# A change to a kernel

A Trainium2 kernel in raw Bass. Each change is traced through the code before it is run; then its result is given, and at the end why.

## The inputs

From the reference program:

~~~python
kernel_name = 'mk_decoder_postln_d2_seqx_r4_19e76b'
~~~

The reference program's inputs, by name, type and shape:

~~~text
x: float32 [4, 512, 512]
fside_BxS2xS2_0: float32 [4, 512, 512]
ctx_1024: float32 [4, 512, 256]
L0_attn_in_proj_w: float32 [2048, 512]
L0_attn_conv_w: float32 [1024, 4]
L0_attn_conv_b: float32 [1024]
L0_attn_x_proj_w: float32 [160, 1024]
L0_attn_dt_proj_w: float32 [1024, 128]
L0_attn_dt_proj_b: float32 [1024]
L0_attn_A_log: float32 [1024, 16]
L0_attn_D: float32 [1024]
L0_attn_out_proj_w: float32 [512, 1024]
L0_ffn_w_gate: float32 [2048, 512]
L0_ffn_w_up: float32 [2048, 512]
L0_ffn_w_down: float32 [512, 2048]
L1_attn_mu_x: float32 [512]
L1_attn_Wx1: float32 [512, 160]
L1_attn_Wx2: float32 [5, 32, 512]
L1_attn_Wr: float32 [512, 256]
L1_attn_Ww1: float32 [512, 64]
L1_attn_Ww2: float32 [64, 256]
L1_attn_bw: float32 [256]
L1_attn_Wk: float32 [512, 256]
L1_attn_Wv: float32 [512, 512]
L1_attn_Wg: float32 [512, 512]
L1_attn_bonus: float32 [32, 8]
L1_attn_gn_w: float32 [16]
L1_attn_gn_b: float32 [16]
L1_attn_Wo: float32 [512, 512]
L1_xattn_in_proj_w: float32 [512, 256]
L1_xattn_conv_w: float32 [512, 1, 4]
L1_xattn_conv_b: float32 [512]
L1_xattn_x_proj_w: float32 [48, 512]
L1_xattn_dt_proj_w: float32 [512, 16]
L1_xattn_dt_proj_b: float32 [512]
L1_xattn_A_log: float32 [512, 16]
L1_xattn_D: float32 [512]
L1_ffn_Wr: float32 [512, 8]
L1_ffn_Wg: float32 [8, 512, 352]
L1_ffn_Wu: float32 [8, 512, 352]
L1_ffn_Wd: float32 [8, 352, 512]
L1_ffn_Sg: float32 [512, 1408]
L1_ffn_Su: float32 [512, 1408]
L1_ffn_Sd: float32 [1408, 512]
L1_ffn_Wsg: float32 [512, 1]
~~~

## The kernel

This version passes the check below. Parts that the changes do not touch are left out, as marked.

~~~python
from contextlib import ExitStack, contextmanager
from itertools import zip_longest
import concourse.bass as bass
from concourse import mybir
F32 = mybir.dt.float32
BF16 = mybir.dt.bfloat16
ALU = mybir.AluOpType
ACT = mybir.ActivationFunctionType
AX = mybir.AxisListType
P = 128
T = 512
HT = T // 2
KM = 4
# ... lines 14 to 16 left out
SLOT = 1536
RING = 3
SPLIT_RING = 4
# ... lines 20 to 24 left out
J1, KI1, TR1 = 4, 2, 16
FFN_TILES = 16
NEXP, FEXP = 8, 352
MOE_TILES = 33
# ... lines 29 to 38 left out
    return range(max(end - CHUNK, 0), end)
def down_pieces(tiles):
    return KM * (chunk_of(tiles, tiles - 1) + 1)
def hidden_slots(tiles):
    return tiles + -(-(down_pieces(tiles) - tiles + lag(tiles)) // 3)
def down_place(tiles, p):
    first = tiles - lag(tiles)
    if p < first:
        return p + lag(tiles), 2 * KM * P
    return tiles + (p - first) // 3, (p - first) % 3 * KM * P
W_FFN = 0
W_MIX = W_FFN + hidden_slots(FFN_TILES)
W_PROJ = W_MIX + 8
W_WO = W_PROJ + 6
W_PREP0 = W_WO + 2
# ... lines 54 to 59 stand in the diff
                  ("cw1", 4 * J1), ("cb1", J1), ("dtb1", J1), ("d1", J1), ("alog1", NST * J1),
                  ("mu", KM), ("bw", 2), ("bonus", 2), ("gnw", KM), ("gnb", KM),
                  ("wr", KM * 9), ("rank", NEXP), ("pick", 2 * GRP)):
    PARAMS[_name] = (_at, _n)
    _at += _n
NPARAM = _at
def expert_pieces(tile):
    cuts, pieces = {0, P}, []
    for p in range(0, P, 32):
        if (tile * P + p) % FEXP == 0:
            cuts.add(p)
    cuts = sorted(cuts)
    for a, b in zip(cuts, cuts[1:]):
        e = (tile * P + a) // FEXP
        if a == 32:
# ... lines 75 to 85 left out
def expert_tiles(e):
    return range(e * FEXP // P, -(-(e + 1) * FEXP // P)) if e < NEXP else range(ROUTED, MOE_TILES)
class WeightStream:
    def __init__(self, source, ring, landed, used, order):
        self.source, self.ring, self.landed, self.used = source, ring, landed, used
        self.order = order
        self.at = {slot: n for n, slot in enumerate(order)}
        self.issued = 0
        self.owed = 0
    def number(self, slot):
        if slot in self.at:
            return self.at[slot]
        return sum(s < slot for s in self.order)
    def load_until(self, sp, slot, ahead, last):
        while self.issued < min(self.number(slot) + ahead, self.number(last)):
# ... lines 101 to 107 stand in the diff
        pe.wait_ge(self.landed[n % RING], 16 * (n // RING + 1))
        return self.ring[:, n % RING, :, :]
    def done(self, slots=1):
        self.owed += slots
    def tell(self, product):
        if self.owed:
            product.then_inc(self.used, self.owed)
            self.owed = 0
class WeightSplitter:
    SEMAPHORES = [f"landed{i}" for i in range(SPLIT_RING)] + [f"stored{i}" for i in range(SPLIT_RING)] + ["high", "low_dve", "low_pool", "low_act", "rest"]
    def __init__(self, source, split, whole, parts, slots, pool_share, banks=None):
# ... lines 119 to 129 stand in the diff
        if self.by_pe(n):
            engine.wait_ge(self.low_act, sum(self.by_pe(i) for i in range(n + 1)))
        elif self.by_pool(n):
            engine.wait_ge(self.low_pool, sum(self.by_pool(i) for i in range(n + 1)))
        else:
            engine.wait_ge(self.low_dve, sum(not self.by_pe(i) and not self.by_pool(i) for i in range(n + 1)))
    def rest_part(self, pe, n, ident, minus):
        before = sum(self.by_pe(i) for i in range(n))
# ... lines 138 to 171 stand in the diff
def high(x):
    flat = x.bitcast(BF16)
    if len(x.shape) == 3:
        return flat.rearrange("p k (t two) -> p k t two", two=2)[:, :, :, 1]
    return flat.rearrange("p (t two) -> p t two", two=2)[:, :, 1]
def low(engine, out, x):
    return engine.tensor_tensor(out, x, high(x), ALU.subtract)
def halves(region):
    return region.bitcast(BF16)
def product(k, pe, out, w, at, m, x_hi, x_lo, start, stop, rows=P, tell=False):
    rows = rows if isinstance(rows, slice) else slice(0, rows)
    w_hi, w_lo = w[rows, 0, at:at + m], w[rows, 1, at:at + m]
    mm = pe.matmul(out, w_hi, x_hi, start=start, stop=False)
    if tell:
# ... lines 186 to 188 left out
def stream_block(k, sp, slots_end, last=NSLOTS):
    k.w.load_until(sp, slots_end, RING - 1, last)
class ScanInputs:
    def __init__(self, k, which, source, banks, slots, dt_banks=None, row_banks=None):
        self.k, self.which, self.source, self.banks, self.slots = k, which, source, banks, slots
        self.dt_banks = dt_banks or banks
        self.row_banks = row_banks or banks
        self.J, self.TR = ((J0, TR0), (J1, TR1))[which]
# ... lines 197 to 199 left out
        self.ts, self.ts_lo = k.bc[0:self.TR, 7168:7168 + T], halves(k.hh[0][0:self.TR, 0:T // 2])
# ... lines 201 to 207 left out
    def bank(self, n):
        return self.k.ps[:, self.banks[n % 2], :]
# ... lines 210 to 215 left out
    def part(self, i):
        return slice(i * self.half, (i + 1) * self.half)
    def first_tap(self, act, j):
        if j >= 3:
            act.wait_ge(self.xs, j - 2)
        act.activation(self.v(j), self.source(j), ACT.Identity, bias=self.cb[:, j:j + 1],
# ... lines 222 to 225 left out
    def take_low(self, act):
        act.wait_ge(self.ts_mm, 1)
        act.activation(self.ts, self.bank(0)[0:self.TR, :], ACT.Copy).then_inc(self.ts_in, 1)
        act.wait_ge(self.bcs_mm, 1)
        act.activation(self.k.scan_rows, self.bank(1), ACT.Copy).then_inc(self.bcs_in, 1)
# ... lines 231 to 233 left out
    def exponential(self, act, i):
        act.wait_ge(self.absd, (i + 1) * self.half)
        act.activation(self.dt[:, self.part(i), :], self.dt[:, self.part(i), :], ACT.Exp, scale=-1.0).then_inc(self.spexp, 1)
    def logarithm(self, act, i):
        act.wait_ge(self.spexp, i + 1)
        act.activation(self.dt[:, self.part(i), :], self.dt[:, self.part(i), :], ACT.Ln, bias=1.0).then_inc(self.spln, 1)
    def act_row(self, act, r):
        act.wait_ge(self.row_mm, r + 1)
        act.activation(self.row(r), self.row_bank(r), ACT.Copy, scale=16.0).then_inc(self.row_in, 1)
    def other_taps(self, dve, j):
        v, x = self.v(j), self.source(j)
# ... lines 245 to 260 left out
    def total(self, dve, i):
        part = self.part(i)
        dve.wait_ge(self.spln, i + 1)
        dve.wait_ge(self.zread, (i + 1) * self.half)
        dve.tensor_tensor(self.dt[:, part, :], self.dt[:, part, :], self.dtx[:, part, :], ALU.add).then_inc(self.dtsum, 1)
        if self.which == 1:
            dve.wait_ge(self.dtsum, i + 1)
            dve.tensor_tensor(self.dtx[:, part, :], self.dt[:, part, :], self.y[:, part, :], ALU.mult)
# ... lines 269 to 275 left out
    def weights(self, pe, name):
        return self.k.w.wait(pe, self.slots[name])
    def low_product(self, pe, c):
# ... lines 279 to 284 left out
        for out, at, m, done in ((self.bank(0)[0:self.TR, :], n * width, self.TR, self.ts_mm),
                                 (self.bank(1), n * width + self.TR, P, self.bcs_mm)):
            mm = product(k, pe, out, wt, at, m, high(self.y[:, c, :]), self.ylo[:, c, :], c == 0, c == self.J - 1, tell=(at == n * width))
# ... lines 288 to 291 left out
    def dt_product(self, pe, j):
        k = self.k
        wt = self.weights(pe, "dt")
        at = 0 if self.which == 0 else self.J * (self.TR + P)
# ... lines 296 to 301 left out
        product(k, pe, self.dt_bank(j), wt, at + j * P, P, high(self.ts), self.ts_lo, True, True, rows=self.TR,
                tell=(j == 0)).then_inc(self.dtp, 1)
        if j == self.J - 1:
            k.w.done()
    def spread_row(self, pe, r):
        count = len(self.row_banks)
        if r == 0:
            pe.wait_ge(self.spread, 1)
            pe.wait_ge(self.bcs_in, 1)
        if r < count:
            taken = [j + 1 for j in range(self.J) if self.dt_banks[j % len(self.dt_banks)] == self.row_banks[r]]
            if taken:
                pe.wait_ge(self.zread, taken[-1])
        if r >= count:
            pe.wait_ge(self.row_in, r + 1 - count)
# ... lines 317 to 330 stand in the diff
                wt = k.w.wait(pe, slot + j // 3)
                if j >= 4:
                    pe.wait_ge(copied, j - 3)
                for c in range(KM):
                    if j == 0:
                        pe.wait_ge(xsplit, c + 1)
                    mm = product(k, pe, k.ps[:, j % 4, :], wt, ((j % 3) * KM + c) * P, P, high(k.first_x[:, c, :]),
                                 k.first_x_lo[:, c, :], c == 0, c == KM - 1, tell=(c == 0))
                mm.then_inc(proj, 1)
                if j % 3 == 2 or j == J0 - 1:
                    k.w.done()
            for j in range(J0):
                s.low_product(pe, j)
            for j in range(J0):
                s.dt_product(pe, j)
            for r in range(2 * GRP):
                s.spread_row(pe, r)
        @blk.scalar
        def _(act):
            for j in range(J0):
                act.wait_ge(proj, j + 1)
                act.activation(k.projected[:, j, :], k.ps[:, j % 4, :], ACT.Copy).then_inc(copied, 1)
                act.wait_ge(copied, j + 1)
# ... lines 354 to 363 stand in the diff
                s.logarithm(act, i)
# ... lines 365 to 372 stand in the diff
                low(dve, k.first_x_lo[:, c, :], k.first_x[:, c, :]).then_inc(xsplit, 1)
            for j in range(J0):
                s.other_taps(dve, j)
            s.split_low(dve)
            for j in range(J0):
                s.positive(dve, j)
            for r in range(2 * GRP):
                s.dve_row(dve, r)
            for i in range(2):
                s.total(dve, i)
def second_preparation(nc, k, slot, last, sources, store=None):
    with ExitStack() as ctx:
        def sem(name):
            return k.sem(f"second_{name}")
        xsplit, proj, copied, gproj, gated, gsplit, mgate, msplit = [
            sem(n) for n in ("xsplit", "proj", "copied", "gproj", "gated", "gsplit", "mgate", "msplit")]
        ctx_in, res_in, weights_in, stored = [sem(n) for n in ("ctx_in", "res_in", "weights_in", "stored")]
# ... lines 390 to 394 left out
        if store is not None:
            norm = LayerNorm(k, "ln5", k.xc, k.xr, [k.ps[:, 6 + h, 0:HT] for h in range(2)], [k.ps[:, 6 + h, HT:T] for h in range(2)], True)
        gates_in = k.dt0
        ym_lo = halves(k.held[:, 0:4, :].rearrange("p j t -> p (j t)")).rearrange("p (j t) -> p j t", t=T)
        rlo = halves(k.held[:, 4:6, :].rearrange("p j t -> p (j t)")).rearrange("p (j t) -> p j t", t=T)
# ... lines 400 to 405 left out
        def _(sp):
# ... lines 407 to 409 left out
            k.w.load_until(sp, slot, RING - 1, last)
            sp.dma_start(residual, x_src).then_inc(res_in, 16)
            sp.dma_start(k.guw, weights_src).then_inc(weights_in, 16)
            stream_block(k, sp, NSLOTS, last)
            sp.wait_ge(weights_in, 16)
            sp.wait_ge(res_in, 16)
            if norm:
                sp.wait_ge(norm.out, 4)
                sp.dma_start(store, k.xr[:]).then_inc(stored, 16)
                sp.wait_ge(stored, 16)
        @blk.tensor
        def _(pe):
            def project(j):
                wt = k.w.wait(pe, slot)
# ... lines 424 to 431 left out
            def gate(j):
                wt = k.w.wait(pe, W_PROJ + 3 + j // 3)
# ... lines 434 to 473 left out
            for c in range(0 if here else 3, J1):
# ... lines 475 to 479 left out
            for j in range(J1):
# ... lines 481 to 496 left out
        def _(act):
            def copy_x(j):
                act.wait_ge(proj, j + 1)
                act.activation(s.source(j), k.ps[:, 4 + j % 2, :], ACT.Copy).then_inc(copied, 1)
# ... lines 501 to 526 left out
            for j in range(J1):
# ... lines 528 to 540 left out
        def _(pool):
# ... lines 542 to 545 left out
            if here:
                for j in range(J1):
# ... lines 548 to 561 left out
        def _(dve):
# ... lines 563 to 595 left out
            for j in range(J1):
# ... lines 597 to 604 left out
def hidden_and_scan(nc, k, tag, tiles, slot, which, gated, last, splitter=None, early=()):
    J = None if which is None else (J0, J1)[which]
# ... lines 607 to 609 left out
    pieces = down_pieces(tiles) if tiles else 0
# ... lines 611 to 613 left out
    with ExitStack() as ctx:
        def sem(name):
            return k.sem(f"{tag}_{name}")
        if splitter:
            splitter.begin([sem(n) for n in splitter.SEMAPHORES])
        def split_now(step, lag=0):
            if not splitter or step >= blocks:
                return []
            count = len(splitter.slots)
            first, end = [at * (count + 2) // blocks for at in (step, step + 1)]
            return [n - lag for n in range(first, end) if 0 <= n - lag < count]
        gate_mm, up_mm, th, silu, hid, weighted = [sem(n) for n in ("gate_mm", "up_mm", "th", "silu", "hid", "weighted")]
        hidlo, xsplit, down, taken = [sem(n) for n in ("hidlo", "xsplit", "down", "taken")]
        dt_mm, dtx_mm, decay, others = [sem(n) for n in ("dt_mm", "dtx_mm", "decay", "others")]
# ... lines 628 to 662 left out
        def _(sp):
            stream_block(k, sp, slot + (hidden_slots(tiles) if tiles else 0), last)
            if splitter:
                splitter.move(sp)
        @blk.tensor
        def _(pe):
            def spread_dt(s):
                if s >= 1:
                    pe.wait_ge(decay, s)
                at = slice(32 * (s % 4), 32 * (s % 4) + 32)
                pe.matmul(dt_bank, k.headmean[at, :], dt[at, s // 4, :], start=True, stop=True).then_inc(dt_mm, 1)
            def spread_dtx(s):
                if s >= 1:
                    pe.wait_ge(inp, s)
                at = slice(32 * (s % 4), 32 * (s % 4) + 32)
                if which == 0:
                    if s // 4 + 1 > made:
                        pe.wait_ge(dtx_in, s // 4 + 1 - made)
                    source = k.dtx_now[at, s // 4 % 2, :]
                else:
                    source = dtx[at, s // 4, :]
                pe.matmul(dtx_bank, k.headmean[at, :], source, start=True, stop=True).then_inc(dtx_mm, 1)
# ... lines 685 to 693 left out
            def gate(jt):
                wt = k.w.wait(pe, slot + jt)
                if jt >= 2:
                    pe.wait_ge(silu, jt - 1)
                for c in range(KM):
                    mm = product(k, pe, gate_bank(jt), wt, c * P, P, high(k.xr[:, c, :]), xlo[:, c, :], c == 0, c == KM - 1,
                                 tell=(c == 0))
                mm.then_inc(gate_mm, 1)
            def up(jt):
                wt = k.w.wait(pe, slot + jt)
                if jt >= 2:
                    pe.wait_ge(hid, jt - 1)
                for c in range(KM):
                    mm = product(k, pe, up_bank(jt), wt, (KM + c) * P, P, high(k.xr[:, c, :]), xlo[:, c, :], c == 0, c == KM - 1)
                mm.then_inc(up_mm, 1)
            def down_piece(p):
                at_slot, at = down_place(tiles, p)
                wt = k.w.wait(pe, slot + at_slot)
# ... lines 712 to 715 left out
                for r, j in enumerate(chunk):
                    j %= HELD
                    mm = product(k, pe, down_bank(p), wt, at + r * P, P, high(held[:, j, :]), held_lo[j], r == 0, r == len(chunk) - 1,
                                 tell=(r == 0))
                mm.then_inc(down, 1)
                if at_slot >= tiles and (p == pieces - 1 or down_place(tiles, p + 1)[0] != at_slot):
                    k.w.done()
            def spread_weights(jt):
                q = 32 * ((jt + 3) % 4)
                for a, b, e in new_weights(jt):
# ... lines 726 to 729 left out
                    pe.matmul(weight_bank(e)[a:b, :], k.ident[q:q + 32, q + e:q + e + 1].broadcast_to([32, b - a]),
# ... lines 731 to 748 left out
            for step in range(steps):
# ... lines 750 to 758 left out
                for n in split_now(step, 1):
                    if splitter.by_pe(n):
                        splitter.rest_part(pe, n, k.ident, k.minus)
# ... lines 762 to 768 left out
        def _(act):
# ... lines 770 to 776 left out
            def decays(s):
                def exponential(n, source):
                    return act.activation(k.da[s % 2][:, n, 1:T], source, ACT.Exp, scale=rate[:, GRP * s + n:GRP * s + n + 1])
                if carried:
# ... lines 781 to 784 left out
                    a.then_inc(others, 1)
                    act.wait_ge(others, s + 1)
# ... lines 787 to 806 left out
            for step in range(steps):
# ... lines 808 to 813 left out
                if early and step == blocks - 1:
                    act.wait_ge(dtx_mm, blocks)
                    for dst, src in early:
                        act.dma_start(dst, src).then_inc(early_in, 16)
                for n, late in zip_longest(split_now(step), split_now(step, 2)):
                    if late is not None and splitter.by_pe(late):
                        splitter.take_rest(act, late)
                    if n is not None:
                        splitter.high_part(act, n)
            if early:
                act.wait_ge(early_in, 16 * len(early))
        @blk.vector
        def _(dve):
# ... lines 827 to 860 left out
            def low_part(jt):
                dve.wait_ge(weighted if gated else hid, jt + 1)
                low(dve, held_lo[jt % HELD], held[:, jt % HELD, :]).then_inc(hidlo, 1)
            def take_down(p):
                m = p % KM
                dve.wait_ge(down, p + 1)
                if p < KM:
                    dve.tensor_copy(k.xc[:, m, :], down_bank(p)).then_inc(taken, 1)
                else:
                    dve.wait_ge(taken, p + 1 - KM)
                    dve.tensor_tensor(k.xc[:, m, :], k.xc[:, m, :], down_bank(p), ALU.add).then_inc(taken, 1)
            if which == 0 and not made:
                inputs_of(0)
            if tiles and not gated:
                for c in range(KM):
                    low(dve, xlo[:, c, :], k.xr[:, c, :]).then_inc(xsplit, 1)
            if blocks:
                inputs(0)
            for step in range(steps):
                if step < blocks:
                    scan(step)
                    for n in split_now(step, 1):
                        if not splitter.by_pe(n):
                            splitter.low_part(dve, n)
# ... lines 885 to 896 left out
                if step < tiles:
                    low_part(step)
                if carried and step == 1:
                    half = slice(J // 2, J)
# ... lines 901 to 908 left out
class LayerNorm:
    def __init__(self, k, tag, parts, residual, mean_bank, var_bank, shared=False):
        self.shared = shared
        self.k, self.parts, self.residual, self.mean_bank, self.var_bank = k, parts, residual, mean_bank, var_bank
# ... lines 913 to 915 left out
    def half(self, region, h, pair):
        return region[:, 2 * pair:2 * pair + 2, h * HT:(h + 1) * HT]
    def over(self, row):
        return row[:, None, :].broadcast_to([P, 2, HT])
    def means(self, pe):
        k = self.k
        for h in range(2):
            for c in range(KM):
                pe.wait_ge(self.res, 2 * h + c // 2 + 1)
                mm = pe.matmul(self.mean_bank[h], k.meanmat[:], k.xc[:, c, h * HT:(h + 1) * HT], start=(c == 0), stop=(c == KM - 1))
# ... lines 926 to 928 left out
    def variances(self, pe):
        k = self.k
        for h in range(2):
            for c in range(KM):
                pe.wait_ge(self.sq, 2 * h + (2 if self.shared else c // 2 + 1))
                mm = pe.matmul(self.var_bank[h], k.meanmat[:], k.xr[:, c, h * HT:(h + 1) * HT], start=(c == 0), stop=(c == KM - 1))
            mm.then_inc(self.var, 1)
    def squares(self, act):
        k = self.k
        for h in range(2):
            for pair in range(2):
                act.wait_ge(self.cent, 2 * h + pair + 1)
                act.activation(self.half(k.xr, h, pair), self.half(k.xc, h, pair), ACT.Square).then_inc(self.sq, 1)
# ... lines 942 to 951 left out
    def sums(self, dve):
        for h in range(2):
            for pair in range(2):
                dve.tensor_tensor(self.half(self.k.xc, h, pair), self.half(self.parts, h, pair), self.half(self.residual, h, pair),
                                  ALU.add).then_inc(self.res, 1)
    def centred(self, dve):
        xc = self.k.xc
        for h in range(2):
            dve.wait_ge(self.mean, h + 1)
            for pair in range(2):
                dve.tensor_tensor(self.half(xc, h, pair), self.half(xc, h, pair), self.over(self.mean_bank[h]),
                                  ALU.subtract).then_inc(self.cent, 1)
    def scaled(self, dve):
        k = self.k
        for h in range(2):
            dve.wait_ge(self.rs, h + 1)
            for pair in range(2):
                dve.tensor_tensor(self.half(k.xr, h, pair), self.half(k.xc, h, pair), self.over(self.factor[h]),
                                  ALU.mult).then_inc(self.out, 1)
def layer_norm(nc, k, tag, parts, slots_end, last, store=None, load=None, ranges=(), residual=None):
    with ExitStack() as ctx:
        stored, loaded, ranged = [k.sem(f"{tag}_{n}") for n in ("stored", "loaded", "ranged")]
        norm = LayerNorm(k, tag, parts, k.xr if residual is None else residual, [k.ps[:, 4 + h, 0:HT] for h in range(2)],
# ... lines 975 to 977 left out
        def _(sp):
# ... lines 979 to 983 left out
            if store is not None:
                sp.wait_ge(norm.out, 4)
                sp.dma_start(store, k.xr[:]).then_inc(stored, 16)
                sp.wait_ge(stored, 16)
# ... lines 988 to 1002 left out
def quant_linear(nc, k, tag, kt, xt, wt, w_range, hidden, slots_end, last):
    with ExitStack() as ctx:
        def sem(name):
            return k.sem(f"{tag}_{name}")
# ... lines 1007 to 1076 left out
        def _(act):
# ... lines 1078 to 1081 left out
            for c in range(kt):
                act.activation(ws[:, c, :], wt[:, c, :], ACT.Copy, scale=col(4)[:, c:c + 1]).then_inc(smooth_w, 1)
            for s in range(2):
                for c in range(kt):
                    act.wait_ge(back, s * kt + c + 1)
                    act.activation(qT[:, s, c, :], psb[:, 4 * s + c, 0:T], ACT.Copy).then_inc(copied, 1)
            act.wait_ge(scale_bc, 1)
            act.activation(k.row[:], k.ps[:, 4, :], ACT.Copy).then_inc(bc_copied, 1)
# ... lines 1090 to 1118 left out
def mix_inputs(nc, k, slot, last):
    with ExitStack() as ctx:
# ... lines 1121 to 1126 left out
        def _(dve):
            dve.tensor_scalar(k.delta[:, :, 0:1], k.xr[:, :, 0:1], -1.0, None, ALU.mult).then_inc(dl, 1)
            for c in range(KM + 1):
                if c < KM:
                    dve.tensor_tensor(k.delta[:, c, 1:T], k.xr[:, c, 0:T - 1], k.xr[:, c, 1:T], ALU.subtract).then_inc(dl, 1)
                if c >= 1:
                    dve.wait_ge(dl, c + 1)
                    dve.scalar_tensor_tensor(out=k.mx[0][:, c - 1, :], in0=k.delta[:, c - 1, :], scalar=k.mu[:, c - 1:c],
                                             in1=k.xr[:, c - 1, :], op0=ALU.mult, op1=ALU.add).then_inc(mixed, 1)
# ... lines 1136 to 1144 left out
        def _(pe):
            wt = k.w.wait(pe, slot)
# ... lines 1147 to 1159 left out
def mix_projections(nc, k, slot, last, next_x=None):
    with ExitStack() as ctx:
# ... lines 1162 to 1164 left out
        FIRST = {0: 0, 1: 2, 2: 5, 3: 7, 4: 11}
# ... lines 1166 to 1173 left out
        def _(pe):
# ... lines 1175 to 1178 left out
            slots = (slot, slot + 1, slot + 2, slot + 3, slot + 5)
            def mixes(i):
                wt = k.w.wait(pe, slots[i])
                q = 32 * (i % 4)
                for f in range(KM):
                    if i >= 1:
                        pe.wait_ge(mult, (i - 1) * KM + f + 1)
                    product(k, pe, k.ps[:, f, :], wt, f * P, P, high(k.zrow(i)), k.zrow_lo(i), True, True,
                            rows=slice(q, q + 32)).then_inc(mus, 1)
            mixes(0)
            for i in range(5):
                if i + 1 < 5 and i != 3:
                    mixes(i + 1)
                wt = k.w.wait(pe, slots[i])
                pe.wait_ge(msplit, KM * (i + 1))
                m, m_lo = k.mx[i % 2], k.mx_lo[i % 2]
                if i == 1:
                    bank = free_bank(2)
# ... lines 1197 to 1206 left out
                for o in range(2 if i in (0, 2) else 4):
                    if o == 2:
                        wt = k.w.wait(pe, slots[i] + 1)
                        if i == 3:
                            mixes(4)
                    at = 512 + (o % 2) * KM * P if o < 2 else (o - 2) * KM * P
                    bank = free_bank(FIRST[i] + o)
# ... lines 1214 to 1233 left out
        def _(pool):
            for i in range(5):
                for f in range(KM):
                    pool.wait_ge(mult, i * KM + f + 1)
                    pool.tensor_tensor(k.mx[i % 2][:, f, :], k.mx[i % 2][:, f, :], k.xr[:, f, :], ALU.add).then_inc(added, 1)
# ... lines 1239 to 1243 left out
        def _(act):
            dst = [k.rr[:, 0, :], k.rr[:, 1, :], None, k.ew[:, 0, :], k.ew[:, 1, :], k.kk[:, 0, :], k.kk[:, 1, :]]
            dst += [k.vv[:, o, :] for o in range(4)]
            for n in range(15):
                act.wait_ge(outp, n + 1)
                bank = k.ps[:, 4 + n % 4, :]
                if n == 2:
                    act.activation(k.lowrank[:], bank[0:64, :], ACT.Tanh).then_inc(lowr, 1)
                    act.wait_ge(lowr, 1)
                    act.activation(k.junk[:, 0:1], k.eps[:, 0:1], ACT.Copy).then_inc(taken, 1)
                elif n in (3, 4):
                    act.activation(dst[n], bank, ACT.Exp, bias=k.bw[:, n - 3:n - 2]).then_inc(taken, 1)
                elif n < 11:
                    act.activation(dst[n], bank, ACT.Copy).then_inc(taken, 1)
                else:
                    act.activation(k.gg[:, n - 11, :], bank, ACT.Silu).then_inc(taken, 1)
def mix_scan(nc, k, ahead, last):
    with ExitStack() as ctx:
# ... lines 1262 to 1265 left out
        stored = [k.sem(f"mixs_stored{i}") for i in range(4)]
        blk = ctx.enter_context(nc.Block())
        G = 8
        kvb = [k.bc[:, at:at + 2048] for at in (0, 2048, 6144)]
        NB = len(kvb)
        def read_states(engine, g, a, b):
            quartet = lambda region: region.rearrange("p (v t) -> p v t", v=4)[:, a:b, :]
            return engine.tensor_tensor(quartet(kvb[g % NB]), quartet(k.hh[g % 2][:, 0:2048]),
# ... lines 1274 to 1283 left out
        def _(sp):
            stream_block(k, sp, W_WO, last)
        @blk.scalar
        def _(act):
# ... lines 1288 to 1291 left out
            if ahead:
                for n in range(J0):
                    act.wait_ge(proj, n + 1)
                    act.activation(k.projected[:, n, :], project_bank(n), ACT.Copy).then_inc(taken, 1)
                for j in range(J0):
                    act.wait_ge(proj, J0 + j + 1)
                    if j >= 4:
                        act.wait_ge(stored[j % 4], 16)
                    act.activation(staged(j), project_bank(J0 + j), ACT.Silu).then_inc(taken, 1)
                    act.wait_ge(taken, J0 + j + 1)
                    act.dma_start(k.gates_dram[:, j, :], staged(j)).then_inc(stored[j % 4], 16)
                for i in range(4):
                    act.wait_ge(stored[i], 32)
# ... lines 1305 to 1351 left out
        def _(pe):
            def spread(g):
# ... lines 1354 to 1357 left out
                for i in range(4):
                    sel = k.key_rows_b[32 * i:32 * i + 32, q, :]
                    row = slice(32 * i, 32 * i + 32)
# ... lines 1361 to 1378 left out
            def project(n):
                wt = k.w.wait(pe, W_PROJ + (n // J0) * 3 + n % J0 // 3)
# ... lines 1381 to 1402 left out
def close_batch(nc, k, ahead, last):
    with ExitStack() as ctx:
        def sem(name):
            return k.sem(f"close_{name}")
# ... lines 1407 to 1413 left out
        after_mixer = LayerNorm(k, "ln3", k.ps[:, 0:KM, :], k.xr, *stats)
        after_states = LayerNorm(k, "ln4", k.y1, k.xr, *stats)
        s = ScanInputs(k, 0, lambda j: k.projected[:, j, :], (6, 7), {"low": W_PREP0, "dt": W_PREP0 + 1}, (6, 7, 2, 3), (4, 5, 6, 7)) if ahead else None
        blk = ctx.enter_context(nc.Block())
        o = k.oo
        S = k.xc[:, 0, :]
        def buf(i, w=NEXP):
            return S[:, i * 40:i * 40 + 4 * w].rearrange("p (c e) -> p c e", c=4)
        weights = k.xc[:, 1, :].rearrange("p (c r e) -> p c r e", c=4, r=4)
        logit_bank = k.ps[:, 0, 0:64].rearrange("p (c e) -> p c e", c=4)
        def first_rows(engine, step):
            for g in range(4):
                engine.dma_start(k.da[step][32 * g:32 * g + 32, 0, 1:T], k.dt0[32 * step:32 * step + 32, 0, 1:T]).then_inc(first_in[step], 16)
        @blk.sync
        def _(sp):
            stream_block(k, sp, W_MOE, last)
# ... lines 1430 to 1434 left out
        def _(pe):
# ... lines 1436 to 1448 left out
            for c in range(KM):
                pe.wait_ge(sq, c + 1)
                mm = pe.matmul(k.ps[:, 5, :], k.headmean[:], k.xc[:, c, :], start=(c == 0), stop=(c == KM - 1))
# ... lines 1452 to 1466 left out
            for c in range(4):
                for f in range(KM):
                    mm = pe.transpose(k.ps[:, c, f * P:(f + 1) * P], k.xr[:, f, c * P:(c + 1) * P], k.ident[:])
# ... lines 1470 to 1485 left out
            for c in range(4):
                pe.wait_ge(after_states.out, 2 * (c // 2) + 2)
                for f in range(KM):
                    mm = pe.matmul(k.ps[:, 0, c * 16:c * 16 + 9], k.xr[:, f, c * P:(c + 1) * P], k.wr[:, f * 9:(f + 1) * 9],
# ... lines 1490 to 1492 left out
            for c in range(4):
                mm = pe.matmul(k.ps[:, 1, c * P:(c + 1) * P], k.xc[:, 1, c * P:(c + 1) * P], k.ident[:],
# ... lines 1495 to 1497 left out
        def _(act):
            def share(c):
                act.activation(k.offset[:, c, :], k.gg[:, c, :], ACT.Copy, scale=k.gnb[:, c:c + 1])
                act.activation(k.gg[:, c, :], k.gg[:, c, :], ACT.Copy, scale=k.gnw[:, c:c + 1]).then_inc(scaled, 1)
# ... lines 1502 to 1513 left out
            for c in range(KM):
                act.wait_ge(cent, c + 1)
                act.activation(k.xc[:, c, :], o[:, c, :], ACT.Square).then_inc(sq, 1)
# ... lines 1517 to 1533 left out
            for c in range(4):
                act.wait_ge(turned, c + 1)
                act.activation(k.xc[:, c, :], k.ps[:, c, :], ACT.Silu).then_inc(zg, 1)
# ... lines 1537 to 1557 left out
            act.activation(k.weight_rows, k.ps[:, 1, :], ACT.Copy)
# ... lines 1559 to 1578 left out
        def _(dve):
# ... lines 1580 to 1616 left out
            for c in range(4):
                dve.wait_ge(zg, c + 1)
                dve.tensor_tensor(k.y1[:, c, :], k.xc[:, c, :], k.y1[:, c, :], ALU.mult).then_inc(yz, 1)
# ... lines 1620 to 1640 left out
            dve.memset(k.xc[:, 1, :], 0.0).then_inc(gates, 1)
            for c in range(KM):
                low(dve, k.moe_xlo[:, c, :], k.xr[:, c, :])
# ... lines 1644 to 1662 left out
            copies = lambda region, w: region[:, :, None, :].broadcast_to([P, 4, 4, w])
# ... lines 1664 to 1670 left out
def set_constants(nc, k, params_src, squares_src, loads):
    with ExitStack() as ctx:
# ... lines 1673 to 1692 left out
        def _(dve):
# ... lines 1694 to 1696 left out
            dve.tensor_scalar(k.minus, k.ident, -1.0, None, ALU.mult)
            dve.tensor_copy(k.identb, k.ident).then_inc(neg, 1)
# ... lines 1699 to 1701 left out
def split_weights(nc, k, splitter):
    with ExitStack() as ctx:
        splitter.begin([k.sem(f"split_{n}") for n in splitter.SEMAPHORES])
        blk = ctx.enter_context(nc.Block())
        @blk.sync
        def _(sp):
            splitter.move(sp)
        @blk.scalar
        def _(act):
            for n in range(len(splitter.slots)):
                splitter.high_part(act, n)
        @blk.vector
        def _(dve):
            for n in range(len(splitter.slots)):
                if not splitter.by_pool(n):
                    splitter.low_part(dve, n)
        @blk.gpsimd
        def _(pool):
            for n in range(len(splitter.slots)):
                if splitter.by_pool(n):
                    splitter.low_part(pool, n)
def decoder(nc, xT, guwT, ctxT, wstream, params, squares, out):
    with ExitStack() as ctx:
# ... lines 1725 to 1728 left out
        r0 = sb("r0", [P, 16384])
        r1 = sb("r1", [P, 6144])
        k.r0 = r0
        tiles = lambda reg, a, n: reg[:, a:a + n * T].rearrange("p (j t) -> p j t", t=T)
        k.y0, k.held, k.dt0, k.dtx0 = [tiles(r0, i * 4096, 8) for i in range(4)]
        k.delta, k.vv, k.gg, k.oo = [tiles(r0, i * 2048, 4) for i in range(4)]
        k.rr, k.kk, k.ew, k.rbk = [tiles(r0, 8192 + i * 1024, 2) for i in range(4)]
        k.lowrank = r0[0:64, 12288:12288 + T]
        k.junk = r0[:, 12800:12801]
        k.y1, k.dt1, k.dtx1 = [tiles(r1, i * 2048, 4) for i in range(3)]
        k.z = tiles(r1, 5120, 2)
        k.xn, k.xn_lo = tiles(r1, 2048, KM), halves(r1[:, 4096:5120]).rearrange("p (c t) -> p c t", t=T)
        k.projected = tiles(r0, 12288, J0)
        k.weight_rows = r1[:, 0:T]
        k.ffn_xlo = halves(r0[:, 0:1024]).rearrange("p (c t) -> p c t", t=T)
        k.moe_xlo = halves(r1[:, 4608:5632]).rearrange("p (c t) -> p c t", t=T)
        k.z_lo = halves(r0[:, 13568:14080]).rearrange("p (i t) -> p i t", t=T)
        k.zrow = lambda i: k.z[32 * (i % 4):32 * (i % 4) + 32, i // 4, :]
        k.zrow_lo = lambda i: k.z_lo[32 * (i % 4):32 * (i % 4) + 32, i // 4, :]
        k.lowrank_lo = halves(r0[0:64, 13312:13568])
        k.next_x = tiles(r0, 12288, KM)
        k.xr, k.xc = [sb(n, [P, KM, T]) for n in ("xr", "xc")]
# ... lines 1751 to 1755 left out
        k.mx_lo = [halves(k.bc[:, 4096 + i * 1024:5120 + i * 1024]).rearrange("p (c t) -> p c t", t=T) for i in range(2)]
# ... lines 1757 to 1760 left out
        k.stage = [r1[:, 5120:5632], r1[:, 5632:6144], k.bc[:, 5120:5632], k.bc[:, 5632:6144]]
        k.guw_range, k.ctx_range = r0[:, 14848:14848 + KM], r0[:, 14848 + KM:14848 + KM + 2]
        k.first_x_lo = halves(k.bc[:, 6144:7168]).rearrange("p (c t) -> p c t", t=T)
        k.y_lo = halves(k.hh[1][:, 0:2048]).rearrange("p (c t) -> p c t", t=T)
# ... lines 1765 to 1767 left out
        held_ctx = halves(sb("held_first", [P, 2 * T])).rearrange("p (c t) -> p c t", t=T)
        k.held_lo = [held_ctx[:, i, :] for i in range(CHUNK)] + [held_more[:, i, :] for i in range(CHUNK)]
        k.ffn_t = [k.row, r0[:, 1024:1024 + T]]
        k.moe_t = [k.row, r1[:, 5632:5632 + T]]
        k.states = [k.hh[0][:, 0:GRP * T], k.hh[1][:, 0:GRP * T], k.bc[:, 4096:4096 + GRP * T], k.bc[:, 6144:6144 + GRP * T],
                    r0[:, 12288:12288 + GRP * T], r0[:, 14336:14336 + GRP * T]]
# ... lines 1774 to 1781 left out
        k.ident, k.meanmat, k.headmean = [k.squares[:, i, :] for i in range(3)]
        k.key_sum, k.key_rows = [[k.squares[:, 3 + 2 * i + q, :] for q in range(2)] for i in range(2)]
        k.identb = sb("identb", [P, P], BF16)
        k.minus = halves(k.held[:, 0, 0:P // 2])
        def param(name):
            at, n = PARAMS[name]
            return k.params[:, at:at + n]
# ... lines 1789 to 1792 left out
        ring = ctx.enter_context(nc.sbuf_tensor("ring", [P, RING, 2, SLOT], BF16))[:, :, :, :]
        k.gates_dram = nc.dram_tensor("gates_dram", (P, J0, T), F32, kind="Internal").ap()
        wsplit = nc.dram_tensor("wsplit", (NSLOTS, P, 2, SLOT), BF16, kind="Internal").ap()
        k.ps = ctx.enter_context(nc.psum_tensor("ps", [P, 8, T], F32))[:, :, :]
        @contextmanager
        def cleared(order=None):
            with ExitStack() as own:
                held, outer = [], k.sem
                def sem(name):
                    held.append(own.enter_context(nc.semaphore(name)))
                    return held[-1]
                if order is not None:
                    k.w = WeightStream(wsplit, ring, [sem(f"w_landed{i}") for i in range(RING)], sem("w_used"), order)
# ... lines 1806 to 1814 left out
                    def _(act):
                        for s in held[1::4]:
                            act.sem_clear(s)
                    @blk.vector
                    def _(dve):
                        for s in held[2::4]:
                            dve.sem_clear(s)
                    @blk.sync
                    def _(sp):
                        for s in held[3::4]:
                            sp.sem_clear(s)
        k.sem = None
        first_slots = [*range(W_PROJ, W_PROJ + 3), W_PREP0, W_PREP0 + 1]
        with cleared(first_slots):
            set_constants(nc, k, params, squares, [(k.first_x, xT[0])])
# ... lines 1830 to 1840 stand in the diff
            second_preparation(nc, k, W_PREP1, NSLOTS, sources(0))
        def sequence(b, ahead):
            last = NSLOTS if ahead else W_PREP1
            skipped = [] if ahead else [*range(W_PROJ, W_WO), *range(W_PREP0, W_MOE)]
            with cleared([n for n in range(last) if n not in skipped]):
                with cleared():
                    layer_norm(nc, k, "ln0", k.ps[:, 0:KM, :], W_FFN, last, ranges=[(k.guw_range, k.guw), (k.ctx_range, k.ctxT)],
                               residual=k.next_x)
                    quant_linear(nc, k, "q0", KM, k.xr, k.guw, k.guw_range, True, W_FFN, last)
                    quant_linear(nc, k, "q1", 2, k.xc[:, 0:2, :], k.ctxT, k.ctx_range, False, W_FFN, last)
                    layer_norm(nc, k, "ln1", k.xc, W_FFN, last)
                with cleared():
                    hidden_and_scan(nc, k, "ffn", FFN_TILES, W_FFN, 1, False, last)
                    layer_norm(nc, k, "ln2", k.xc, W_MIX, last)
                    mix_inputs(nc, k, W_MIX, last)
                    mix_projections(nc, k, W_MIX + 1, last, xT[b + 1] if ahead else None)
                with cleared():
                    mix_scan(nc, k, ahead, last)
                    close_batch(nc, k, ahead, last)
                with cleared():
                    hidden_and_scan(nc, k, "moe", MOE_TILES, W_MOE, 0 if ahead else None, True, last,
                                    early=[(k.ctxT, ctxT[b + 1]), (k.dt0, k.gates_dram)] if ahead else ())
                    if not ahead:
                        layer_norm(nc, k, "ln5", k.xc, last, last, store=out[b])
                if ahead:
                    with cleared():
                        second_preparation(nc, k, W_PREP1, last, sources(b + 1), out[b])
# ... lines 1868 to 1875 left out
def _slots(np, i):
    def pad(*parts):
        s = np.zeros((P, SLOT), np.float32)
        at = 0
        for p in parts:
            s[:p.shape[0], at:at + p.shape[1]] = p
            at += p.shape[1]
        return s
    def split(w, cols, n):
        return [pad(w[:, j * cols:min((j + 1) * cols, w.shape[1])]) for j in range(n)]
    by_v = lambda w: w.reshape(T, 32, 16).transpose(0, 2, 1).reshape(T, T)
    mixer0 = split(_tiles(np, i["L0_attn_out_proj_w"].T, J0, KM, False), SLOT, 3)
    x_part, gate_part = i["L0_attn_in_proj_w"].T[:, :J0 * P], i["L0_attn_in_proj_w"].T[:, J0 * P:]
    gates0 = split(_tiles(np, gate_part, KM, J0), SLOT, 3)
# ... lines 1890 to 1892 left out
    prep1 = [pad(_tiles(np, i["L1_xattn_in_proj_w"].T, 2, 4)),
             mixer0[0],
             pad(*low_tiles(i["L1_xattn_x_proj_w"], J1, TR1), i["L1_xattn_dt_proj_w"].T),
             mixer0[1], mixer0[2]]
    def hidden(g, u, d):
        n = g.shape[1] // P
        a = np.zeros((hidden_slots(n), P, SLOT), np.float32)
# ... lines 1900 to 1902 left out
        for p in range(down_pieces(n)):
            slot, at = down_place(n, p)
            for r, j in enumerate(chunk_tiles(n, p // KM)):
                a[slot, :, at + r * P:at + (r + 1) * P] = d[j * P:(j + 1) * P, p % KM * P:(p % KM + 1) * P]
# ... lines 1907 to 1921 left out
    s += split(_tiles(np, x_part, KM, J0), SLOT, 3) + gates0
    s += split(_tiles(np, wo, KM, 4, False), 1024, 2)
# ... lines 1924 to 1933 left out
def _params(np, i):
    v = {
        "cw0": _cols(i["L0_attn_conv_w"], J0), "cb0": _cols(i["L0_attn_conv_b"], J0), "dtb0": _cols(i["L0_attn_dt_proj_b"], J0),
        "d0": _cols(i["L0_attn_D"], J0), "alog0": _by_state(i["L0_attn_A_log"]),
        "cw1": _cols(i["L1_xattn_conv_w"].reshape(T, 4), J1), "cb1": _cols(i["L1_xattn_conv_b"], J1),
        "dtb1": _cols(i["L1_xattn_dt_proj_b"], J1), "d1": _cols(i["L1_xattn_D"], J1), "alog1": _by_state(i["L1_xattn_A_log"]),
# ... lines 1940 to 1947 left out
def kernel(**inputs):
# ... lines 1949 to 1957 left out
    arrays = {
# ... lines 1959 to 1961 left out
        "wstream": _slots(np, i),
# ... lines 1963 to 1972 left out
~~~

## The check

Each version is built for the chip and then run in the instruction-level simulator with its race detector on. The run must end, and the outputs must be finite and agree with the reference within bounds. A version can fail by a data race, a semaphore race, a deadlock, NaN or inf, wrong values, a read of memory that it has not written, or a refusal by the build. The simulator fills memory that was never written with NaN and refuses most reads of bytes that still belong to an earlier tile.

## Change 1, to the kernel above

~~~diff
--- before.py
+++ after.py
@@ -54,6 +54,14 @@
 W_MOE = W_PREP0 + 2
 W_PREP1 = W_MOE + hidden_slots(MOE_TILES)
 NSLOTS = W_PREP1 + 5
+def hidden_columns(tiles):
+    columns = [2 * KM * P] * tiles + [0] * (hidden_slots(tiles) - tiles)
+    for p in range(down_pieces(tiles)):
+        slot, at = down_place(tiles, p)
+        columns[slot] = max(columns[slot], at + KM * P)
+    return columns
+SLOT_COLUMNS = (hidden_columns(FFN_TILES) + [640, 1536, 1024, 1536, 1536, 1024, 1536, 1024] + [1536, 1536, 1024] * 2 + [1024] * 2
+                + [1536] * 2 + hidden_columns(MOE_TILES) + [1024, 1536, J1 * (TR1 + P) + J1 * P, 1536, 1024])
 PARAMS = {}
 _at = 0
 for _name, _n in (("cw0", 4 * J0), ("cb0", J0), ("dtb0", J0), ("d0", J0), ("alog0", NST * J0),
@@ -101,7 +109,9 @@
             n = self.issued
             if n >= RING:
                 sp.wait_ge(self.used, n - RING + 1)
-            sp.dma_start(self.ring[:, n % RING, :, :], self.source[self.order[n]]).then_inc(self.landed[n % RING], 16)
+            slot = self.order[n]
+            at = slice(0, SLOT_COLUMNS[slot])
+            sp.dma_start(self.ring[:, n % RING, :, at], self.source[slot][:, :, at]).then_inc(self.landed[n % RING], 16)
             self.issued += 1
     def wait(self, pe, slot):
         n = self.number(slot)
@@ -119,11 +129,12 @@
         self.source, self.split, self.whole, self.parts, self.slots = source, split, whole, parts, slots
         self.pool_share = pool_share
         self.banks = banks
+        self.columns = [SLOT_COLUMNS[slot] for slot in slots]
     def begin(self, sems):
         self.landed, self.stored = sems[0:SPLIT_RING], sems[SPLIT_RING:2 * SPLIT_RING]
         self.high_done, self.low_dve, self.low_pool, self.low_act, self.rest = sems[2 * SPLIT_RING:]
     def by_pool(self, n):
-        return self.pool_share and n % 4 == 3
+        return n % self.pool_share == self.pool_share - 1 if self.pool_share else False
     def by_pe(self, n):
         return self.banks is not None and n % 3 != 0
     def wait_low(self, engine, n):
@@ -138,34 +149,43 @@
         pe.wait_ge(self.high_done, n + 1)
         if before:
             pe.wait_ge(self.low_act, before)
-        for c in range(3):
-            at = slice(c * T, (c + 1) * T)
-            pe.matmul(self.banks[:, c, :], ident, self.whole[n % SPLIT_RING][:, at], start=True, stop=False)
-            mm = pe.matmul(self.banks[:, c, :], minus, self.parts[n % SPLIT_RING][:, 0, at], start=False, stop=True)
+        for c in range(-(-self.columns[n] // T)):
+            at = slice(c * T, min((c + 1) * T, self.columns[n]))
+            bank = self.banks[:, c, 0:at.stop - at.start]
+            pe.matmul(bank, ident, self.whole[n % SPLIT_RING][:, at], start=True, stop=False)
+            mm = pe.matmul(bank, minus, self.parts[n % SPLIT_RING][:, 0, at], start=False, stop=True)
         mm.then_inc(self.rest, 1)
     def take_rest(self, act, n):
         act.wait_ge(self.rest, sum(self.by_pe(i) for i in range(n + 1)))
-        act.activation(self.parts[n % SPLIT_RING][:, 1, :], self.banks.rearrange("p c t -> p (c t)"), ACT.Copy).then_inc(self.low_act, 1)
-    def move(self, sp):
+        at = slice(0, self.columns[n])
+        act.activation(self.parts[n % SPLIT_RING][:, 1, at], self.banks.rearrange("p c t -> p (c t)")[:, at], ACT.Copy).then_inc(self.low_act, 1)
+    def move(self, sp, between=None):
         count = len(self.slots)
         for n in range(count + 3):
             if n < count:
                 if n >= SPLIT_RING:
                     self.wait_low(sp, n - SPLIT_RING)
-                sp.dma_start(self.whole[n % SPLIT_RING], self.source[self.slots[n]]).then_inc(self.landed[n % SPLIT_RING], 16)
+                at = slice(0, self.columns[n])
+                sp.dma_start(self.whole[n % SPLIT_RING][:, at], self.source[self.slots[n]][:, at]).then_inc(self.landed[n % SPLIT_RING], 16)
+            if between:
+                between(n)
             if n >= 3:
                 self.wait_low(sp, n - 3)
-                sp.dma_start(self.split[self.slots[n - 3]], self.parts[(n - 3) % SPLIT_RING]).then_inc(self.stored[(n - 3) % SPLIT_RING], 16)
+                at = slice(0, self.columns[n - 3])
+                sp.dma_start(self.split[self.slots[n - 3]][:, :, at],
+                             self.parts[(n - 3) % SPLIT_RING][:, :, at]).then_inc(self.stored[(n - 3) % SPLIT_RING], 16)
         for i in range(SPLIT_RING):
             sp.wait_ge(self.stored[i], 16 * len(range(i, count, SPLIT_RING)))
     def high_part(self, act, n):
         act.wait_ge(self.landed[n % SPLIT_RING], 16 * (n // SPLIT_RING + 1))
         if n >= SPLIT_RING:
             act.wait_ge(self.stored[n % SPLIT_RING], 16 * (n // SPLIT_RING))
-        act.activation(self.parts[n % SPLIT_RING][:, 0, :], self.whole[n % SPLIT_RING], ACT.Copy).then_inc(self.high_done, 1)
+        at = slice(0, self.columns[n])
+        act.activation(self.parts[n % SPLIT_RING][:, 0, at], self.whole[n % SPLIT_RING][:, at], ACT.Copy).then_inc(self.high_done, 1)
     def low_part(self, engine, n):
         engine.wait_ge(self.high_done, n + 1)
-        engine.tensor_tensor(self.parts[n % SPLIT_RING][:, 1, :], self.whole[n % SPLIT_RING], self.parts[n % SPLIT_RING][:, 0, :],
+        at = slice(0, self.columns[n])
+        engine.tensor_tensor(self.parts[n % SPLIT_RING][:, 1, at], self.whole[n % SPLIT_RING][:, at], self.parts[n % SPLIT_RING][:, 0, at],
                              ALU.subtract).then_inc(self.low_pool if self.by_pool(n) else self.low_dve, 1)
 class Core:
     pass
@@ -317,14 +337,21 @@
         q = slice(32 * (r % GRP), 32 * (r % GRP) + 32)
         at = P * (r // GRP)
         pe.matmul(self.row_bank(r), self.k.spread[q, at:at + P], self.k.scan_rows[q, :], start=True, stop=True).then_inc(self.row_mm, 1)
-def first_preparation(nc, k, slot, last):
+def first_preparation(nc, k, slot, last, splitter):
     with ExitStack() as ctx:
+        splitter.begin([k.sem(f"more_{n}") for n in splitter.SEMAPHORES])
+        count = len(splitter.slots)
+        early = 2
         xsplit, proj, copied = [k.sem(f"start_{n}") for n in ("xsplit", "proj", "copied")]
         s = ScanInputs(k, 0, lambda j: k.projected[:, j, :], (4, 5), {"low": W_PREP0, "dt": W_PREP0 + 1})
         blk = ctx.enter_context(nc.Block())
         @blk.sync
         def _(sp):
-            stream_block(k, sp, W_PREP0 + 2, last)
+            k.w.load_until(sp, slot, RING, last)
+            def more_weights(n):
+                if n in (2, 4):
+                    k.w.load_until(sp, slot, RING + n // 2, last)
+            splitter.move(sp, more_weights)
         @blk.tensor
         def _(pe):
             for j in range(J0):
@@ -354,10 +381,14 @@
                 s.first_tap(act, j)
                 if j >= 1:
                     s.silu(act, j - 1)
+                if j < SPLIT_RING:
+                    splitter.high_part(act, j)
             s.silu(act, J0 - 1)
             s.take_low(act)
             for j in range(J0):
                 s.magnitude(act, j)
+                if j % 2 == 1 and SPLIT_RING + j // 2 < count:
+                    splitter.high_part(act, SPLIT_RING + j // 2)
             for i in range(2):
                 s.exponential(act, i)
             for i in range(2):
@@ -365,8 +396,12 @@
         @blk.gpsimd
         def _(pool):
             s.build_spread(pool)
+            for n in range(early):
+                splitter.low_part(pool, n)
             for j in range(J0):
                 s.split_x(pool, j)
+            for n in range(early, count):
+                splitter.low_part(pool, n)
         @blk.vector
         def _(dve):
             for c in range(KM):
@@ -1830,11 +1865,14 @@
             more = halves(k.held[:, 1:4, :].rearrange("p j t -> p (j t)")).rearrange("p (i f) -> p i f", i=2)
             ring_parts = [*(ring[:, i, :, :] for i in range(RING)), more]
             spare = lambda region: [region[:, i * SLOT:(i + 1) * SLOT] for i in range(SPLIT_RING)]
-            split_weights(nc, k, WeightSplitter(wstream, wsplit, spare(r1), ring_parts, first_slots, True))
-            first_preparation(nc, k, W_PROJ, W_MOE)
-            others = [n for n in range(NSLOTS) if n not in first_slots]
+            split_weights(nc, k, WeightSplitter(wstream, wsplit, spare(r1), ring_parts, first_slots, 4))
+            part = lambda region: halves(region).rearrange("p (i f) -> p i f", i=2)
+            free_parts = [more, part(r0[:, 6144:6144 + SLOT]), *(part(reg[:, 0:3, :].rearrange("p k t -> p (k t)")) for reg in (k.xr, k.xc))]
+            more_slots = [n for n in range(NSLOTS) if n not in first_slots][:8]
+            first_preparation(nc, k, W_PROJ, W_MOE, WeightSplitter(wstream, wsplit, spare(r1), free_parts, more_slots, 1))
+            others = [n for n in range(NSLOTS) if n not in first_slots + more_slots]
             hidden_and_scan(nc, k, "first", 0, W_MOE, 0, False, W_MOE,
-                            WeightSplitter(wstream, wsplit, spare(r1), ring_parts, others, False, k.ps[:, 3:6, :]))
+                            WeightSplitter(wstream, wsplit, spare(r1), ring_parts, others, 0, k.ps[:, 3:6, :]))
         def sources(b):
             return xT[b], guwT[b], ctxT[b]
         with cleared([W_PREP1, W_PROJ + 3, W_PREP1 + 1, W_PREP1 + 2, W_PROJ + 4, W_PREP1 + 3, W_PROJ + 5, W_PREP1 + 4]):
~~~

### Trace

1. The hunks in order.
 - `SLOT_COLUMNS`: a new table with one width per weight slot.
 - `load_until`: loads `self.ring[:, n % RING, :, at]` from the same columns of `wsplit`.
 - `WeightSplitter`: keeps `self.columns`, and `by_pool` becomes a modulus. `rest_part`, `take_rest`, `move`, `high_part` and `low_part` are cut to `columns[n]`. `move` gains a `between` callback.
 - `first_preparation`: runs a second splitter with 13 semaphores `more_*`. SP gets a new order, ACT gets `high_part` calls, and Pool gets `low_part` calls.
 - `decoder`: 8 slots (`more_slots`) move to that splitter. Wholes are in `r1`; parts are in `held[1:4]`, `r0[6144:7680]`, `xr[0:3]` and `xc[0:3]`.

2. Does `SLOT_COLUMNS` line up with the slot numbers? After `hidden_columns(FFN_TILES)` come 8 (`W_MIX`), 6 (`W_PROJ`), 2 (`W_WO`), 2 (`W_PREP0`), the MoE part, then 5. The offsets `+8`, `+6`, `+2`, `+2` and `NSLOTS = W_PREP1 + 5` agree.

3. Is any width smaller than what PE reads?
 - Hidden: gate and up read up to (KM + 3)*P + P = 1024. A down piece reads at most `at` + 4*P = `at` + 512, since `chunk_tiles` gives at most CHUNK = 4 tiles. `max(columns[slot], at + KM * P)` covers it. Every extra slot holds at least one piece, because `hidden_slots` is the ceiling of the same count over 3, so no width stays 0.
 - Mix: slot 0 is 640. `zrow` has five rows of 32, so 160 columns times KM = 640. In `mix_projections`, `slots` are +0, +1, +2, +3, +5. For i = 0, 2, 3, 4 the first slot ends at 512 + 2*512 = 1536; the second slots of i = 3 and i = 4 end at 1024. The table entries 1..7 are 1536, 1024, 1536, 1536, 1024, 1536, 1024, which match. The reads of i = 1 are left out; a 64-wide low rank takes 512 + 256 columns, and two 128-wide outputs bring it to 1024.
 - Projections: `split(..., SLOT, 3)` of 4096 columns gives 1536, 1536, 1024. `wo` uses 1024 each. `W_PREP0` keeps the full 1536.
 - Prep1: `_tiles(..., 2, 4)` is 1024. `mixer0` has 8*4*128 = 4096 columns, hence 1536, 1536, 1024. The low slot is J1*(TR1+P) = 576 plus J1*P = 512, total 1088, and `dt_product` starts at `self.J * (self.TR + P)` = 576. The order in `prep1` is x, mixer0[0], low, mixer0[1], mixer0[2], equal to the table.
 So no printed read goes past the loaded columns.

4. Narrow PE subtraction. For 640 columns: `-(-640 // 512)` = 2; c = 1 takes 512:640 into bank columns 0:128. For 1088: three trips, the last taking 64 columns. `take_rest` reads the flattened banks at 0:columns, exactly the bytes written. Each bank's `start=True` matmul is followed by its own accumulate, so no open group is cleared. ACT's read waits on `rest`, and the next write waits on `low_act`.

5. `by_pool`. Share 4 gives n % 4 == 3 as before. Share 0 gives False. Share 1 gives n % 1 == 0 for all n, so `wait_low(n)` waits `low_pool >= n + 1`, and `low_part` increments `low_pool`. Counts agree.

6. SP in `first_preparation`. `number(W_PROJ)` is 0 and `number(W_MOE)` is 5.
 - `load_until(..., RING)` issues ring loads 0, 1, 2 with no wait. Then `move` loads whole 0, 1, 2.
 - At n = 2 the callback goes to 4 and waits `used >= 1`.
 - n = 3: load whole 3, wait `low_pool >= 1`, store 0.
 - n = 4: wait low 0, load slot 4 into whole[0], callback to 5 with `used >= 2`, wait low 1, store 1.
 - Middle trip n = 7: wait low 3, load whole[3], wait low 4, store 4. Trips 8 to 10 store 5, 6, 7. The final waits are 32 on each `stored`.

7. Can `used >= 1` depend on SP's later work? PE finishes j = 0..2 without a `copied` wait, and j = 3 has none either (`if j >= 4`). Its `tell` is at c = 0 and its weights, ring load 1, were issued. `used >= 2` comes at j = 6, c = 0, which needs `copied >= 3`, so ACT must pass j = 0 and 1. There ACT does `high_part(0)` and `high_part(1)`, whose loads were issued at n = 0, 1. No cycle.

8. ACT at j = 3 does `high_part(3)`, whose load comes after `used >= 1` only; met by step 7. After `magnitude` at j = 1, 3, 5, 7 it does 4, 5, 6, 7, so all 8 are covered. `high_part(4)` needs `landed[0] >= 32` and `stored[0] >= 16`, issued at n = 4 and n = 3. Before this, PE's `low_product` and `dt_product` need ring loads 3 and 4; the latter is issued at n = 4, after `low_pool >= 1`.

9. Does Pool hold anything up? `low_part(0)` and `(1)` need `high_done` 1 and 2, done by ACT at j = 0 and 1, which need no `split_x`. Then come `split_x` 0..7, then `low_part(2..7)`. `low_part(2)` unblocks store 2 (n = 5) and the load of 6. `high_part(6)` needs both, and they need only low 2. `high_part(7)` needs load 7 and store 3, behind low 3. `low_part(4)` needs high 4. The chain always goes backwards. `build_spread` is left out but still runs first.

10. Buffer reuse. The load of n+4 into `whole[n % 4]` waits for `low_pool`, which follows `high_done`, so both readers are done. `high_part(n+4)` waits `stored`, and `low_part(n+4)` waits that `high_done`, so the store has read both halves. Do two DMAs share a semaphore in flight, which the Trainium skill's DMA page warns about? Load 4 on `landed[0]` is issued only after load 0 landed; store 4 waits for low 4, which follows `stored[0] >= 16`. Closed.

11. Regions. `spare(r1)` is 4*1536 = 6144, all of `r1`; y0, dt0 and projected are in `r0`, outside it. `more` is r0 4608:6144 and the next part 6144:7680, adjacent and disjoint; `k.minus` lies at 4096:4160. y0 ends at 4096 and dt0 starts at 8192. `xr` and `xc` parts are 1536 floats each, giving bf16 [P, 2, 1536]. Could `ScanInputs` or `first_x` use those? `ylo` and `v` lines are left out, but in `close_batch` the same which = 0 object runs with `oo`, `gg`, `xr` and `xc` busy. `first_x_lo` is in `bc` and `ts` too. The definition of `first_x` is left out; nothing printed places it in `xr`, `xc` or `r1`.

12. Pool's new subtract has float32 and bf16 SBUF inputs and a bf16 SBUF output, no PSUM, so the Trainium skill's GPSIMD page allows it. 13 added semaphores in the first `cleared` stay below the 256 on the core, of which some are reserved, by the visible lists.

13. Coverage. `more_slots` is slots 0..7, all FFN; `others` excludes both lists, so each slot is split once. `split_now` spreads count + 2 over the blocks for any count; `take_rest(n-2)` still precedes `high_part(n)`. All five ring loads are issued, so the later `stream_block` issues nothing while the ring serves as parts.

14. No fault found. The riskiest access is the parts overlay on `xr`, `xc` and `held` during `first_preparation`, together with SP's `used` waits inside `move`. The first closes on the printed region map, apart from the unseen `first_x`; the second closes on `if j >= 4`. The forecast is a pass.

Verdict before the run: it passes the check (chance of passing: 88 in 100).

### Result

The version deadlocked.

~~~text
DeadlockException: Deadlock detected!
simulate(): machine quiescent with 64 timeline(s) still parked — deadlock:
  core 0 I-165: parked on SemWait { wait: SyncWait { sync_type: semaphore, id: 103, ant_name: Some("w_used"), wait_mode: sem_ge_imm, wait_value: Some(2), wait_reg: None }, receive_overhead_ns: 0 }
  core 0 I-272: parked on SemWait { wait: SyncWait { sync_type: semaphore, id: 137, ant_name: Some("start_copied"), wait_mode: sem_ge_imm, wait_value: Some(2), wait_reg: None }, receive_overhead_ns: 29 }
  core 0 I-441: parked on SemWait { wait: SyncWait { sync_type: semaphore, id: 122, ant_name: Some("more_landed0"), wait_mode: sem_ge_imm, wait_value: Some(16), wait_reg: None }, receive_overhead_ns: 8 }
~~~

## Trying a fix

The message shows SP parked on `w_used` >= 2, PE on `start_copied` >= 2 (j = 5) and ACT on `more_landed0` >= 16, in `high_part(0)`. Pool and DVE are not shown. In `load_until` the added `slot = self.order[n]` rebinds the parameter that `self.number(slot) + ahead` reads on the next turn. After load n the bound is n + 3, so the first call runs on past 3 to 5. Load 3 passes on `used` >= 1; load 4 waits for 2, told only at j = 6. PE stops at j = 5 because ACT copied j = 0 only, then waits for whole 0, which `move` has not issued. The repair must keep the caller's slot in the bound. A separate local name does that for every caller; no other printed place has the slip.

~~~diff
--- before.py
+++ after.py
@@ -110,7 +110,7 @@
             if n >= RING:
                 sp.wait_ge(self.used, n - RING + 1)
-            slot = self.order[n]
-            at = slice(0, SLOT_COLUMNS[slot])
-            sp.dma_start(self.ring[:, n % RING, :, at], self.source[slot][:, :, at]).then_inc(self.landed[n % RING], 16)
+            loading = self.order[n]
+            at = slice(0, SLOT_COLUMNS[loading])
+            sp.dma_start(self.ring[:, n % RING, :, at], self.source[loading][:, :, at]).then_inc(self.landed[n % RING], 16)
             self.issued += 1
     def wait(self, pe, slot):
~~~

With the bound fixed, the first call stops after three ring loads, so whole 0, 1 and 2 are issued before `used` >= 1 is waited for, and `used` >= 2 comes only at n = 4. ACT then gets past `high_part(0)` and PE reaches j = 6. The patch adds no buffer or count. What remains is what the deadlock hid: the parts laid over `xr`, `xc` and `held` beside left-out regions, and widths of left-out reads. Both look sound on the printed lines. Chance of passing: 87 in 100.

The patched version passed the check.

The run confirms that keeping the caller's slot in the bound ends the deadlock, and that the order of loads in `move` and the parts laid over `xr`, `xc` and `held` pass the check; the patched version was not run on a chip. The patch cures the fault and gives up nothing: the narrow loads and the second splitter stay. No hunk was tested alone, so none is proven by itself. No other printed place needs mending.

## Why change 1 failed

Python evaluates `self.number(slot)` again on every trip, and SP issues its stream in order, so a wait reached too early holds back every load behind it. Before the change the loop only read `slot`: it indexed with `self.order[n]` directly, so the bound was fixed for the whole call. A chip would hang too: the Trainium skill's hang page lists unsatisfiable semaphore waits as a cause of hangs (not run).

The trace in hindsight. Step 6 went wrong. It stated "`load_until(..., RING)` issues ring loads 0, 1, 2 with no wait. Then `move` loads whole 0, 1, 2", taking the bound as `number(W_PROJ) + 3` for the whole loop. Step 1 had noted only the narrowed columns in `load_until`. Neither step set the unchanged `while` line beside the added assignment to `slot`. Evaluating the condition after n = 1 gives min(1 + 3, 5) = 4, which shows the overrun. The ring loads that step 6 gives to the callbacks at n = 2 and n = 4, with their waits on `used`, belong in this version to the first call, ahead of `move`.

Step 7 then found "No cycle" because it took the splitter's loads for n = 0 and 1 as already issued. Step 8 inherits the same order in placing the load of whole 3 and ring load 4, and step 9 takes `high_part(0)` and `high_part(1)` as done. With the bound kept fixed, the order that these steps describe is the one the patched version runs.

Step 14 closes SP's waits on `if j >= 4`. That covers only `used >= 1`; `used >= 2` depends on `copied` >= 3.

To carry over. When a change adds an assignment inside a `while` loop, check whether the condition reads that name again, be it a parameter or a local, and if it does, evaluate the bound after every trip. Then redo the deadlock check with the loads and waits that the loop really issues before the next call.
